# A change to a kernel

A Trainium2 kernel in raw Bass. Each change is traced through the code before it is run; then its result is given, and at the end why.

## The inputs

From the reference program:

~~~python
kernel_name = 'mk_conv_preact_d2_conv_nchw64_7ad1c0'
_drawn_inputs = setup_inputs
def setup_inputs(seed: int = 0):
    np.random.seed(seed)
    _w = jnp.asarray
    def _rec_inputs():
        import jax
        import jax.numpy as jnp
        _gk = jax.random.key(seed)
        x = -7.109e-05 + 0.9999 * jax.random.normal(jax.random.fold_in(_gk, 1), (16, 64, 256, 256), jnp.float32)
        return x
    x = _rec_inputs()
    def _L0_conv_setup():
        import jax, jax.numpy as jnp
        import numpy as np
        N_HEADS = 4
        key = jax.random.key(seed)
        k1, k2, k3 = jax.random.split(key, 3)
        x = jax.random.normal(k1, (16, 64, 256, 256), dtype=jnp.float32)
        weight_re = jax.random.normal(k2, (4, 16, 16, 32, 17), dtype=jnp.float32) * 0.01
        weight_im = jax.random.normal(k3, (4, 16, 16, 32, 17), dtype=jnp.float32) * 0.01
        bias = jnp.zeros((64, 1, 1), dtype=jnp.float32)
        return {'x': x, 'weight_re': weight_re, 'weight_im': weight_im, 'bias': bias}
    _L0_conv_all = _L0_conv_setup()
    _L0_conv_in = {k: v for k, v in _L0_conv_all.items() if k in ('weight_re', 'weight_im', 'bias', )}
    del _L0_conv_all
    def _L1_conv_setup():
        import jax, jax.numpy as jnp
        import numpy as np
        M_PER_GROUP = 16
        EPS = 0.001
        key = jax.random.key(seed)
        x = jax.random.normal(key, (32, 64, 64, 256), dtype=jnp.float32)
        return {'x': x}
    _L1_conv_all = _L1_conv_setup()
    _L1_conv_in = {k: v for k, v in _L1_conv_all.items() if k in ()}
    del _L1_conv_all
    return {
        "x": x,
        "L0_conv_weight_re": _L0_conv_in["weight_re"],
        "L0_conv_weight_im": _L0_conv_in["weight_im"],
        "L0_conv_bias": _L0_conv_in["bias"],
    }
def setup_inputs(seed=0):
    import zlib
    import numpy as np
    out = dict(_drawn_inputs(seed))
    spreads = {'L0_conv_bias': (0.0, 0.1)}
    factors = {'L0_conv_weight_re': 8.0, 'L0_conv_weight_im': 8.0}
    for name, (base, spread) in spreads.items():
        noise = np.random.default_rng([zlib.crc32(name.encode()), seed]).standard_normal(out[name].shape)
        drawn = base * np.exp(spread * noise) if base else spread * noise
        out[name] = jnp.asarray(drawn.astype(out[name].dtype))
    for name, factor in factors.items():
        out[name] = (out[name] * factor).astype(out[name].dtype)
    return out
~~~

## The kernel

This version passes the check below. Parts that the changes do not touch are left out, as marked.

~~~python
import concourse.bass as bass
from concourse import mybir
from contextlib import ExitStack
import numpy as np
P = 128
HEADS, HC = 4, 16
PAIRS = HC // 2
H = W = 256
KX, KY = 32, 17
KH, KW = 2 * KX, 2 * KY
KG, KA = 4, 8
AREA = H * W
GROUP = 2 * AREA
M = 16
BL = 32
# ... lines 16 to 22 stand in the diff
        out[name] = (at, at + n)
        at += n
    return out, at
def parts(a):
    out = []
    for _ in range(3):
        bits = a.astype(np.float32).view(np.uint32).astype(np.uint64)
        high = ((bits + 0x7FFF + ((bits >> 16) & 1)) & 0xFFFF0000).astype(np.uint32).view(np.float32)
        out.append(high)
        a = a.astype(np.float32) - high
    return out
def tables():
    where, n = columns()
    t = np.zeros((P, n), np.float64)
    def put(name, a, rows=slice(0, P)):
        t[rows, where[name][0]:where[name][1]] = a.reshape(a.shape[0], -1)
    th = 2 * np.pi / H
    hk = np.concatenate([np.cos(th * np.outer(np.arange(KX), np.arange(H))),
                         np.sin(th * np.outer(np.arange(KX), np.arange(H)))])
    wj = np.concatenate([np.cos(th * np.outer(np.arange(KY), np.arange(W))),
                         np.sin(th * np.outer(np.arange(KY), np.arange(W)))])
    cj = np.tile(np.where(np.arange(KY) == 0, 1.0, 2.0), 2) / AREA
    cj[KY] = 0.0
    par, chan, trig, i = np.unravel_index(np.arange(P), (2, 2, 2, NI))
    kx = 2 * i + par
    hk_row = hk[trig * KX + kx]
    put("hc", hk_row.reshape(2, 2, 2 * NI, H)[:, 0, :, 0:P].transpose(2, 0, 1))
    put("ew", wj.T.reshape(2, P, KW).transpose(1, 0, 2))
    hb = hk_row[:, None, :] * (chan[:, None] == np.arange(2))[:, :, None]
    put("hb", hb.reshape(P, 2 * H))
    put("e0", cj[:, None] * wj, slice(0, KW))
    put("e1", cj[:, None] * wj, slice(1, KW + 1))
    rot = np.zeros((P, P))
    for r in range(P):
        rot[r, r + NI if trig[r] == 0 else r - NI] = 1.0 if trig[r] == 0 else -1.0
    put("rot", rot)
    fold = np.zeros((P, KW + 1))
    fold[np.arange(KW + 1), np.arange(KW + 1)] = 1.0
    fold[KH + np.arange(KW + 1), np.arange(KW + 1)] = 1.0
    put("fold", fold)
    put("eye", np.eye(P))
    put("eye32", np.tile(np.eye(BL), (P // BL, 2)))
    dc = np.zeros((P, 1))
    dc[(kx == 0) & (trig == 0)] = 1.0
    put("dc", dc)
    norm = np.where(kx > 0, H / 2, np.where(trig == 0, H, 0))[:, None]
    put("hk", norm / (2 * H))
    put("hh", norm / 2)
    put("sgn", np.tile(np.repeat([-1.0, 1.0], HC), KG)[:, None])
# ... lines 72 to 78 stand in the diff
    put("mean", np.repeat(dc, P, 1) / GROUP)
    e = parts(cj[:, None] * wj)
    y = np.zeros((P, 2, W), np.float32)
    y[0:3 * KW, 0] = np.concatenate([e[0], e[0], e[0]])
    y[0:3 * KW, 1] = np.concatenate([e[1], e[2], e[1]])
    return np.concatenate([t.astype(np.float32), y.reshape(P, 2 * W)], 1)
class Chain:
    def __init__(self, eng, sem):
# ... lines 87 to 89 left out
    def __call__(self, ins):
        ins.then_inc(self.sem, 1)
# ... lines 92 to 98 left out
def whiten_kernel(nc, x, w_re, w_im, bias, table, out):
    f32, bf16 = mybir.dt.float32, mybir.dt.bfloat16
    ALU, ACT, AX = mybir.AluOpType, mybir.ActivationFunctionType, mybir.AxisListType
    B = x.shape[0]
    NU, NP = B * HEADS, B * HEADS * PAIRS
    ROWS = B * HEADS * HC * H
    DENOM = ROWS - 1.0
    where, ncols = columns()
    ds = bass.ds
    x_v = x.rearrange("b c (t p) w -> p (b c) t w", p=P)
    out_v = out.rearrange("b c (t p) w -> p (b c) t w", p=P)
    xh_d = nc.dram_tensor("xh_d", (NU, P, PAIRS, W), f32, kind="Internal").ap()
    gram_d = nc.dram_tensor("gram_d", (NU, P, PAIRS * 2 * BL), f32, kind="Internal").ap()
    spec_d = nc.dram_tensor("spec_d", (2, PAIRS, 2, NU, KX, KY), f32, kind="Internal").ap()
    conv_d = nc.dram_tensor("conv_d", (HEADS, B, 2, 2, KX, PAIRS, KY), f32, kind="Internal").ap()
    cov_d = nc.dram_tensor("cov_d", (P, 2, BL), f32, kind="Internal").ap()
    inv_d = nc.dram_tensor("inv_d", (2 * W // BL, M, M), f32, kind="Internal").ap()
    ctx = ExitStack()
    with ctx:
# ... lines 118 to 121 left out
        bank = [ctx.enter_context(nc.psum_tensor(f"bank{i}", [P, 512], f32)) for i in range(8)]
        tab = sb("tab", [P, ncols])
        reg1 = sb("reg1", [P, NP * KW])
        reg2 = sb("reg2", [P, max(NP * KW, 3 * 4352 + 2 * B * 136)])
        reg3 = sb("reg3", [P, max(NP * KY, 8192 + 512)])
        def T(name, rows=P):
            a, b = where[name]
            return tab[0:rows, a:b]
        def cut(reg, at, *shape):
            n = int(np.prod(shape))
            v = reg[:, at:at + n]
            if len(shape) > 1:
                names = [f"d{i}" for i in range(len(shape))]
                v = v.rearrange(f"p ({' '.join(names)}) -> p {' '.join(names)}",
                                **{k: s for k, s in zip(names[1:], shape[1:])})
            return v, at + n
# ... lines 138 to 151 stand in the diff
        cr, a = cut(reg3, a, 2, PAIRS, KH)
        x_re, _ = cut(reg3, 0, 16, 2, W)
        xh = sb("xh", [P, PAIRS, W])
        psu = sb("psu", [P, PAIRS, KY])
        xht = sb("xht", [P, 2, 2, P])
        gram = sb("gram", [P, PAIRS, 2 * BL])
        gmask = sb("gmask", [P, PAIRS, 2 * BL])
        ssq_part = sb("ssq_part", [P, NP])
        flat = lambda t: t.rearrange("p a b -> p (a b)")
        xh_f, xht_f, gmask_f = flat(xh[:, :, :]), xht[:, :, :, :].rearrange("p a b c -> p (a b c)"), flat(gmask[:, :, :])
        root_in, root_out = (xh_f[:, i * NP:i * NP + NP] for i in range(2))
        r0 = xh_f[:, 2 * 512:2 * 512 + NP]
        aug = xh_f[0:M, 3 * 512:4 * 512].rearrange("p (a b) -> p a b", a=M)
        step_ = xht_f[0:M, :].rearrange("p (a b) -> p a b", a=M)
        pick = gmask_f[:, 0:NP].rearrange("p (u n) -> p u n", n=PAIRS)
# ... lines 167 to 173 stand in the diff
        beta = sb("beta", [P, HEADS * PAIRS])
        qacc, a = cut(reg3, a, W + KW)
        gacc, a = cut(reg3, a, PAIRS * 2 * BL)
        R, a = cut(reg3, a, W)
        R = R[0:KW + 1]
        qt, qtp = sb("qt", [KW, KW + 1]), sb("qtp", [KW, P])
        cov, covg = sb("cov", [P, 2 * BL]), sb("covg", [P, 2 * BL])
        fac = sb("fac", [M, M])
        whit, msum, mwhit = sb("whit", [P, 2, P]), sb("msum", [P, 2, P]), sb("mwhit", [P, W])
        def half_words(a, n):
            return a.bitcast(bf16).rearrange("p (n w) -> p n w", n=n)
        o_sb, a = cut(reg1, 0, 4, 4, W) if NP >= 256 else cut(sb("o_buf", [P, 4096]), 0, 4, 4, W)
        big = reg1 if NP >= 256 else sb("p2_buf", [P, 7168])
        a = a if NP >= 256 else 0
        v_t, a = cut(big, a, 512)
# ... lines 189 to 192 left out
        ey = big[:, a + 1792:a + 2048].bitcast(bf16).rearrange("p (i w) -> p i w", i=2)
        a += 2048
        xt_sb, a = cut(big, a, 2, 2, 512)
        wr, a = cut(big, a, 2, 2, P)
        wp, a = cut(big, a, 2, 2, P)
        cs, a = cut(big, a, 4, 3, KW)
        names = """tab_in beta_in beta_zero
# ... lines 200 to 214 stand in the diff
                    vector=dict(v_split=2, xt_copied=2, d_copied=1, diag_done=1, rot_read=1, q_read=2, o_ready=4),
                    gpsimd=dict(gram_used=2, w_ready=2))
        START = {name: k for starts in HEAD.values() for name, k in starts.items()}
        S = {n: sem(n) for n in names}
        def nth(name, n):
            return S[name], START.get(name, 0) + n
        def head_start(eng, which):
            for name, k in HEAD[which].items():
                eng.sem_inc(S[name], k)
        block = ctx.enter_context(nc.Block())
        @block.sync
        def _(sp):
# ... lines 227 to 229 left out
            for c in range(2):
                sp.dma_start(beta[KX * c:KX * c + 1, :],
                             bias.rearrange("(n c) a b -> c (n a b)", c=2)[c:c + 1, :],
                             allow_slow_non_contiguous=True).then_inc(S["beta_in"], 16)
            def loads(u):
                for j in range(4):
                    sp.wait_ge(*nth(f"x_used{j}", u))
                    sp.dma_start(x_in[:, 4 * j:4 * j + 4], x_v[:, ds(u * HC + 4 * j, 4)]).then_inc(S[f"x_in{j}"], 16)
# ... lines 238 to 286 stand in the diff
            sp.dma_start(cov_d.rearrange("p a b -> p (a b)"), cov[:, :]).then_inc(S["cov_stored"], 16)
            sp.wait_ge(*nth("cov_stored", 16))
            for half in range(2):
                for s in range(2):
                    for q in range(4):
                        g = 8 * half + 4 * s + q
                        row = BL * q + M * s
                        sp.dma_start(aug[g:g + 1, :, 0:M],
                                     cov_d[row:row + M, half, M * s:M * s + M].unsqueeze(0)
# ... lines 296 to 300 left out
            for half in range(2):
                for s in range(2):
                    for q in range(4):
                        g = 8 * half + 4 * s + q
                        row = BL * q + M * s
                        sp.dma_start(whit[row:row + M, half, row:row + M], inv_d[g]).then_inc(S["whit_in"], 16)
            sp.wait_ge(*nth("ms_ready", 1))
            def load(t, j):
                sp.dma_start(x_re[:, 2 * j:2 * j + 2], x_v[:, ds(t * 8 + 2 * j, 2)]).then_inc(S[f"x_re_in{j}"], 16)
            def store(t, j):
                sp.wait_ge(*nth("o_ready", t * 8 + 2 * j + 2))
                sp.dma_start(out_v[:, ds(t * 8 + 2 * j, 2)],
# ... lines 313 to 325 left out
        def _(pe):
# ... lines 327 to 329 left out
            one = dict(start=True, stop=True)
            def products(u, q):
# ... lines 332 to 334 left out
                for half in range(2):
                    for c in range(2):
                        for t in range(2):
                            blk = x_in[:, 2 * q + c, t, P * half:P * half + P]
                            at = W * (q % 2) + P * half
                            ins = mm(bank[q // 2 % 2][:, at:at + P], blk, blk, start=c == 0 and t == 0 and half == 0,
                                     stop=c == 1 and t == 1, skip_group_check=True)
                if q % 2 == 1:
                    ins.then_inc(S["gram_mm"], 1)
# ... lines 344 to 346 left out
                for par in range(2):
                    for c in range(2):
                        row = KH * par + KX * c
                        ins = mm(bank[2 + q % 2][row:row + KX, 0:W], hc[:, par], halves[:, q % 2, par, c], **one)
                ins.then_inc(S["xh_mm"], 1)
            def transposes(u, q):
                pe.wait_ge(*nth("xt_copied", u * PAIRS + q - 1))
                pe.wait_ge(*nth("xh_copied", u * PAIRS + q + 1))
                for half in range(2):
                    ins = mm(bank[4 + q % 2][:, P * half:P * half + P], xh[:, q, P * half:P * half + P], T("eye"),
                             start=half == 0, stop=True, is_transpose=True, skip_group_check=True)
                ins.then_inc(S["xt_mm"], 1)
            def spectrum(u, q):
# ... lines 360 to 362 left out
                for half in range(2):
                    ins = mm(bank[6][:, KW * q:KW * q + KW], xht[:, q % 2, half], ew[:, half],
                             start=half == 0, stop=half == 1, skip_group_check=True)
                if q == PAIRS - 1:
                    ins.then_inc(S["d_mm"], 1)
                if q % 2 == 0:
                    ins.then_inc(S[f"x_used{q // 2}"], 1)
            def turned(u):
                pe.wait_ge(*nth("d_copied", u + 1))
                pe.wait_ge(*nth("rot_read", u))
                mm(bank[7][:, 0:PAIRS * KY].rearrange("p (n y) -> p n y", y=KY), T("rot"),
                   D[:, ds(u * PAIRS, PAIRS), KY:KW], **one).then_inc(S["rot_mm"], 1)
# ... lines 375 to 388 left out
            with pe.Fori(1, NU) as u:
                unit(u)
            transposes(NU - 1, PAIRS - 1)
            spectrum(NU - 1, PAIRS - 2)
            spectrum(NU - 1, PAIRS - 1)
            turned(NU - 1)
            pe.wait_ge(*nth("spectra_ready", 1))
            mm(bank[0][:, 0:NP], T("mean"), D[:, :, 0], **one).then_inc(S["stat_mm"], 1)
            mm(bank[1][:, 0:NP], T("ones"), ssq_part[:, :], **one).then_inc(S["stat_mm"], 1)
            for h in range(HEADS):
                pe.wait_ge(*nth("signed", h + 1))
                for a in range(KA):
                    for part, (y0, y1) in enumerate(((0, 9), (9, KY))):
                        n = h * 2 * KA + 2 * a + part
                        if n >= 2:
                            pe.wait_ge(*nth("mode_act", n - 1))
                            pe.wait_ge(*nth("mode_dve", n - 1))
                        for y in range(y0, y1):
                            for g in range(KG):
                                r = slice(32 * g, 32 * g + 32)
                                ins = mm(bank[2 * g + part][32 * g:32 * g + B, 32 * (y - y0):32 * (y - y0) + 32],
                                         modes_in[r, h % 2, :, KY * a + y],
                                         weights[r, h % 2, :, :, KY * a + y].rearrange("p r o -> p (r o)"), **one)
                        ins.then_inc(S["mode_mm"], 1)
            pe.wait_ge(*nth("conv_in", 16 * 8 * HEADS))
            with pe.Fori(0, NP // 32) as t:
                for e in range(2):
                    pe.wait_ge(*nth("rot2_act", t * 2))
                    mm(bank[2 + e][:, 0:16 * KY], T("rot"),
                       CTf[:, ds(t * 32 + 16 * e, 16)].rearrange("p n y -> p (n y)"), **one).then_inc(S["rot2_mm"], 1)
            pe.wait_ge(*nth("c_ready", 1))
            mm(bank[0][:, 0:NP], T("mean"), C[:, :, 0], **one).then_inc(S["m1_mm"], 1)
            pe.wait_ge(*nth("var_ready", 1))
# ... lines 422 to 434 stand in the diff
            pe.wait_ge(*nth("qt_ready", 1))
            mm(bank[1][0:KW + 1, 0:W], T("fold"), qacc[:, 0:W], start=True, stop=False)
            mm(bank[1][0:KW + 1, 0:W], qt[:, :], T("e0", KW), start=False, stop=True).then_inc(S["r_mm"], 1)
            pe.wait_ge(*nth("r_ready", 1))
            for half in range(2):
                for j in range(4):
                    w0 = P * half + BL * j
                    dst = bank[2][BL * j:BL * j + BL, BL * half:BL * half + BL]
                    e1 = T("e1", KW + 1)[:, w0:w0 + BL]
                    mm(dst, R[:, w0:w0 + BL], e1, start=half == 0, stop=False, skip_group_check=True)
                    mm(dst, e1, R[:, w0:w0 + BL], start=False, stop=False, skip_group_check=True)
                    ins = mm(dst, sneg[0:1, w0:w0 + BL], R[0:1, w0:w0 + BL], start=False, stop=True,
                             skip_group_check=True)
            ins.then_inc(S["cov_mm"], 1)
            for half in range(2):
                ins = mm(bank[3][:, P * half:P * half + P], R[0:1, P * half:P * half + P], T("ones", 1), start=half == 0,
                         stop=True, skip_group_check=True)
            ins.then_inc(S["ms_mm"], 1)
            pe.wait_ge(*nth("ms_ready", 1))
            pe.wait_ge(*nth("whit_in", 16 * 16))
            for half in range(2):
                ins = mm(bank[4][:, P * half:P * half + P], msum[:, half], whit[:, half], start=half == 0, stop=True,
                         skip_group_check=True)
            ins.then_inc(S["mw_mm"], 1)
            pe.wait_ge(*nth("mw_ready", 1))
            def expand(t, q):
                pe.wait_ge(*nth("cs_ready", t * 4 + q + 1))
                pe.wait_ge(*nth("v_split", t * 4 + q - 1))
                mm(bank[q % 2][0:3 * KW, :], cs[:, q].rearrange("p a b -> p (a b)"), T("hb"),
                   **one).then_inc(S["v_mm"], 1)
            def turn(t, q):
                pe.wait_ge(*nth(f"x_re_in{q}", t * 16 + 16))
                for half in range(2):
                    pe.wait_ge(*nth("xt2_copied", t * 8 + 2 * q + half - 1))
                    for c in range(2):
                        for r in range(2):
                            mm(bank[2 + half][:, H * c + P * r:H * c + P * r + P],
                               x_re[:, 2 * q + c, r, P * half:P * half + P], T("eye"), start=c == 0 and r == 0,
                               stop=False, is_transpose=True, skip_group_check=True)
                    pe.wait_ge(*nth("v_split", t * 4 + q + 1))
                    cols = slice(P * half, P * half + P)
                    mm(bank[2 + half][:, :], ey[0:3 * KW, 0, cols], v_1[0:3 * KW, q % 2],
                       start=False, stop=False, skip_group_check=True)
                    mm(bank[2 + half][:, :], ey[0:3 * KW, 1, cols], v_2[0:3 * KW, q % 2],
                       start=False, stop=True, skip_group_check=True).then_inc(S["xt2_mm"], 1)
            def whitened(t, q):
# ... lines 481 to 483 left out
                for c in range(2):
                    pe.wait_ge(*nth("o_ready", t * 8 + 2 * q + c - 3))
                    for r in range(2):
                        for half in range(2):
                            ins = mm(bank[4 + 2 * e + c][:, W * r + P * half:W * r + P * half + P],
                                     xt_sb[:, e, half, H * c + P * r:H * c + P * r + P], wp[:, e, half],
                                     start=r == 0 and half == 0, stop=True, skip_group_check=True)
                            if c == 0 and r == 0 and half == 0:
                                ins.then_inc(S[f"x_re_used{q}"], 1)
                    ins.then_inc(S["o_mm"], 1)
# ... lines 494 to 516 left out
        def _(act):
            head_start(act, "scalar")
            copy = lambda o, i, **k: nc.scalar.activation(o, i, ACT.Copy, **k)
            def spectra_out(u):
                act.wait_ge(*nth("rot_read", u + 1))
                for par in range(2):
                    for c in range(2):
                        for s in range(2):
                            row = KH * par + KX * c + NI * s
                            act.dma_start(spec_d[s, :, c, ds(u, 1), par:KX:2].rearrange("n u k y -> k (n u) y"),
                                          psu[row:row + NI]).then_inc(S["ps_stored"], 16)
            def unit(u, first=False):
                for q in range(PAIRS):
# ... lines 530 to 534 left out
                    copy(xh[:, q], bank[2 + q % 2][:, 0:W]).then_inc(S["xh_copied"], 1)
                    if q % 2 == 1:
# ... lines 537 to 541 left out
                        for i in range(4):
                            r = slice(BL * i, BL * i + BL)
                            ins = copy(gram[r, 2 * j:2 * j + 2].rearrange("p n (f b) -> p (n f) b", f=2),
                                       bank[j % 2][r, :].rearrange("p (n b) -> p n b", b=P)[:, :, BL * i:BL * i + BL])
                        ins.then_inc(S["gram_copied"], 1)
                    if q % 4 == 3:
                        j = q // 4
                        act.wait_ge(*nth("xh_copied", u * PAIRS + q + 1))
                        act.dma_start(xh_d[ds(u, 1), :, 4 * j:4 * j + 4].rearrange("u p a w -> (u p) a w"),
                                      xh[:, 4 * j:4 * j + 4]).then_inc(S[f"xh_out{j}"], 16)
                act.wait_ge(*nth("gram_copied", u * 4 + 4))
                act.dma_start(gram_d[ds(u, 1)].rearrange("u p a -> (u p) a"),
                              flat(gram[:, :, :])).then_inc(S["gram_out"], 16)
            unit(0, first=True)
            with act.Fori(1, NU) as u:
                unit(u)
# ... lines 558 to 566 stand in the diff
                            ins = copy(modes_out[32 * g:32 * g + B, :, a, :, y0:y1],
                                       bank[2 * g + part][32 * g:32 * g + B, 0:32 * (y1 - y0)].rearrange(
                                           "p (y r n) -> p r n y", r=4, n=PAIRS))
                        ins.then_inc(S["mode_act"], 1)
            with act.Fori(0, NP // 32) as t:
                for e in range(2):
                    act.wait_ge(*nth("rot2_mm", t * 2 + e + 1))
                    copy(C[:, ds(t * 32 + 16 * e, 16), KY:KW],
                         bank[2 + e][:, 0:16 * KY].rearrange("p (n y) -> p n y", y=KY),
                         scale=-1.0).then_inc(S["rot2_act"], 1)
# ... lines 577 to 580 left out
            copy(msum[:, :, :].rearrange("p a b -> p (a b)"), bank[3][:, 0:W]).then_inc(S["ms_ready"], 1)
            root(act, 3, root_in[0:M, 0:M])
            act.wait_ge(*nth("mw_mm", 1))
            copy(mwhit[:, :], bank[4][:, 0:W], scale=1.0 / ROWS).then_inc(S["mw_ready"], 1)
            def scaled(t, q):
                act.wait_ge(*nth("w_ready", t * 4 + q - 1))
                copy(wr[:, q % 2].rearrange("p a b -> p (a b)"), flat(whit[:, :, :]),
                     scale=r1[:, ds(t * 4 + q, 1)]).then_inc(S["w_scaled"], 1)
            def high(t, q):
                act.wait_ge(*nth("v_mm", t * 4 + q + 1))
# ... lines 591 to 595 left out
            def four(t, last=False):
                for q in range(4):
                    act.wait_ge(*nth("o_mm", t * 8 + 2 * q - 2))
                    for half in range(2):
                        act.wait_ge(*nth("xt2_mm", t * 8 + 2 * q + half + 1))
# ... lines 601 to 615 left out
        def _(pool):
# ... lines 617 to 619 left out
            pool.sem_inc(S["beta_zero"], 1)
            pch(nc.gpsimd.memset(whit[:, :, :], 0.0))
            pool.sem_inc(S["whit_zero"], 1)
            with pool.Fori(0, NU) as u:
                for q in range(PAIRS):
                    if q % 2 == 0:
                        pool.wait_ge(*nth(f"x_in{q // 2}", u * 16 + 16))
                    pool.wait_ge(*nth("xh_mm", u * PAIRS + q - 1))
# ... lines 628 to 633 stand in the diff
            with pool.Fori(0, NU // 2) as t:
                pch.enter(t, 4)
                for e in range(2):
                    pool.wait_ge(*nth(f"gram_in{e}", t * 16 + 16))
                    g3 = lambda a: a.rearrange("p (n b) -> p n b", b=2 * BL)
                    pch(nc.gpsimd.tensor_tensor(
                        out=g3(gram_w), in0=g3(gram_in[:, e]),
                        in1=r1sq[:, ds((t * 2 + e) * PAIRS, PAIRS)].unsqueeze(2).to_broadcast([P, PAIRS, 2 * BL]),
                        op=ALU.mult))
                    pch(nc.gpsimd.tensor_tensor(out=gacc, in0=gacc, in1=gram_w, op=ALU.add))
                    pool.sem_inc(S["gram_used"], 1)
            pch.leave(NU // 2)
# ... lines 646 to 648 left out
            def spectrum_of(t, q):
                pool.wait_ge(*nth("v_mm", t * 4 + q - 3))
                nc.gpsimd.tensor_copy(cs[:, q], C[:, ds(t * 4 + q, 1)].to_broadcast([P, 3, KW])
                                      ).then_inc(S["cs_ready"], 1)
            def four(t, last=False):
                for q in range(4):
# ... lines 655 to 658 left out
                    pool.wait_ge(*nth("o_mm", t * 8 + 2 * q - 2))
                    nc.gpsimd.tensor_tensor(out=wp[:, e], in0=wr[:, e],
                                            in1=T("eye").unsqueeze(1).to_broadcast([P, 2, P]),
                                            op=ALU.add).then_inc(S["w_ready"], 1)
# ... lines 663 to 668 left out
        def _(dve):
# ... lines 670 to 672 left out
            def inverse_root(n, r, a):
                dve.sem_inc(S["root_wanted"], 1)
# ... lines 675 to 682 left out
            def halves_sum(u, q):
# ... lines 684 to 686 left out
                v.tensor_tensor(out=halves[:, q % 2, 0], in0=x_in[:, 2 * q:2 * q + 2, 0],
                                in1=x_in[:, 2 * q:2 * q + 2, 1], op=ALU.add).then_inc(S["sum_made"], 1)
            def xt_copy(u, q):
                dve.wait_ge(*nth("xt_mm", u * PAIRS + q + 1))
                v.tensor_copy(xht[:, q % 2].rearrange("p a b -> p (a b)"),
                              bank[4 + q % 2][:, 0:W]).then_inc(S["xt_copied"], 1)
# ... lines 693 to 696 left out
            def diagonal(u):
# ... lines 698 to 700 left out
                dve.sem_inc(S["diag_done"], 1)
# ... lines 702 to 719 left out
            def turned(u):
                dve.wait_ge(*nth("rot_mm", u + 1))
                dve.wait_ge(*nth("ps_stored", 16 * 8 * u))
                v.tensor_tensor(out=psu[:, :, :], in0=bank[7][:, 0:PAIRS * KY].rearrange("p (n y) -> p n y", y=KY),
                                in1=D[:, ds(u * PAIRS, PAIRS), 0:KY], op=ALU.add).then_inc(S["rot_read"], 1)
            unit(0, first=True)
            with dve.Fori(1, NU) as u:
                ch.enter(u - 1, 2)
                unit(u)
            ch.leave(NU - 1)
            xt_copy(NU - 1, PAIRS - 1)
            diagonal(NU - 1)
            diagonal_sum(NU - 1)
            spectrum_kept(NU - 1)
            turned(NU - 1)
            dve.wait_ge(*nth("d_copied", NU))
            dve.sem_inc(S["spectra_ready"], 1)
            for n in ("xh_out0", "xh_out1", "gram_out"):
                dve.wait_ge(*nth(n, 16 * NU))
            dve.wait_ge(*nth("stat_mm", 2))
            ch(v.tensor_copy(m0[:, :], bank[0][:, 0:NP]))
            ch(v.tensor_copy(ssq[:, :], bank[1][:, 0:NP]))
            ch(v.tensor_tensor(out=tmp[:, :], in0=m0[:, :], in1=m0[:, :], op=ALU.mult))
            ch(v.scalar_tensor_tensor(out=r0[:, :], in0=ssq[:, :], scalar=1.0 / GROUP, in1=tmp[:, :],
                                      op0=ALU.mult, op1=ALU.subtract))
            ch(v.tensor_scalar(root_in[:, :], r0[:, :], EPS_GN, None, ALU.add))
            inverse_root(1, r0[:, :], root_in[:, :])
            for src, dst in ((m0[:, :], m0_row), (r0, r0_row)):
                ch(v.tensor_tensor(out=pick, in0=src.rearrange("p (u n) -> p u n", n=PAIRS),
                                   in1=T("pick").unsqueeze(1).to_broadcast([P, NU, PAIRS]), op=ALU.mult))
                ch(v.tensor_reduce(out=dst, in_=pick, axis=AX.X, op=ALU.add))
            ch(v.tensor_scalar(m0_row, m0_row, T("dcrow"), None, ALU.mult))
            def sign(h):
                dve.wait_ge(*nth(f"weights_in{h % 2}", (h // 2 + 1) * (16 * 32)))
                ch(v.tensor_scalar(weights[:, h % 2, 1], weights[:, h % 2, 1], T("sgn"), None, ALU.mult))
                dve.wait_ge(*nth(f"modes_in_in{h % 2}", (h // 2 + 1) * 16 * KG))
                mi = modes_in[:, h % 2]
                ch(v.tensor_tensor(out=mi[:, :, 0], in0=mi[:, :, 0], in1=m0_row[:, h:NU:HEADS], op=ALU.add))
                ch(v.tensor_tensor(out=mi, in0=mi, in1=r0_row[:, h:NU:HEADS].unsqueeze(2).to_broadcast(
                    [P, B, KA * KY]), op=ALU.mult))
# ... lines 760 to 768 stand in the diff
                        dve.wait_ge(*nth("mode_mm", h * 2 * KA + 2 * a + part + 1))
                        for g in range(2, 4):
                            ins = v.tensor_copy(modes_out[32 * g:32 * g + B, :, a, :, y0:y1],
                                                bank[2 * g + part][32 * g:32 * g + B, 0:32 * (y1 - y0)].rearrange(
# ... lines 773 to 779 stand in the diff
            ch(v.scalar_tensor_tensor(out=b0, in0=beta[:, :].unsqueeze(1).to_broadcast([P, B, HEADS * PAIRS]),
                                      scalar=float(AREA), in1=b0, op0=ALU.mult, op1=ALU.add))
            dve.wait_ge(*nth("rot2_act", NP // 16))
            dve.sem_inc(S["c_ready"], 1)
            dve.wait_ge(*nth("m1_mm", 1))
# ... lines 785 to 801 stand in the diff
            ch(v.memset(qacc, 0.0))
            ch(v.memset(cr.rearrange("p a b c -> p (a b c)"), 0.0))
            dve.sem_inc(S["r1_ready"], 1)
            with dve.Fori(0, NU // 2) as t:
                ch.enter(t, 8)
                for e in range(2):
                    n = ds((t * 2 + e) * PAIRS, PAIRS)
                    dve.wait_ge(*nth("q_mm", t * 2 + e - 1))
                    ch(v.tensor_scalar(crs[:, e, :, W:W + KW], C[:, n], T("hh"), None, ALU.mult))
                    ch(v.tensor_tensor(out=cr[:, e, :, 1:KW + 1], in0=C[:, n],
                                       in1=r1sq[:, n].unsqueeze(2).to_broadcast([P, PAIRS, KW]), op=ALU.mult))
                    ch(v.tensor_scalar(cr[:, e, :, 0], r1[:, n], T("dc"), None, ALU.mult))
                    dve.sem_inc(S["cr_ready"], 1)
                for e in range(2):
                    dve.wait_ge(*nth("q_mm", t * 2 + e + 1))
                    ch(v.tensor_tensor(out=qacc, in0=bank[2 + e][:, 0:W + KW], in1=qacc, op=ALU.add))
                    dve.sem_inc(S["q_read"], 1)
            ch.leave(NU // 2)
            dve.sem_inc(S["qacc_ready"], 1)
            dve.wait_ge(*nth("act_chain", 1))
            ch(v.tensor_tensor(out=qt[:, :], in0=qtp[:, 0:KW + 1], in1=qtp[:, KH:KH + KW + 1], op=ALU.add))
            ch(v.tensor_scalar(qt[:, 0:1], qt[:, 0:1], 2.0, None, ALU.mult))
            dve.sem_inc(S["qt_ready"], 1)
            dve.wait_ge(*nth("r_mm", 1))
            ch(v.tensor_copy(R[:, :], bank[1][0:KW + 1, 0:W]))
            ch(v.tensor_scalar(sneg[:, :], R[0:1, :], -1.0 / ROWS, None, ALU.mult))
            dve.sem_inc(S["r_ready"], 1)
            dve.wait_ge(*nth("gram_used", NU))
            ch(v.tensor_reduce(out=covg[:, :], in_=gacc.rearrange("p (n b) -> p b n", b=2 * BL), axis=AX.X,
                               op=ALU.add))
            dve.wait_ge(*nth("cov_mm", 1))
            ch(v.tensor_tensor(out=cov[:, :], in0=bank[2][:, 0:2 * BL], in1=covg[:, :], op=ALU.add))
            ch(v.tensor_scalar(cov[:, :], cov[:, :], (1.0 - EPS_W) / DENOM / DENOM, None, ALU.mult))
            ch(v.scalar_tensor_tensor(out=cov[:, :], in0=T("eye32"), scalar=EPS_W / DENOM, in1=cov[:, :],
                                      op0=ALU.mult, op1=ALU.add))
            dve.sem_inc(S["cov_ready"], 1)
# ... lines 838 to 841 left out
            for j in range(M - 1):
                n = M - 1 - j
                ch(v.reciprocal(fac[:, 0:1], aug[:, j, j:j + 1]))
                ch(v.tensor_scalar(fac[:, 1:1 + n], aug[:, j + 1:M, j], fac[:, 0:1], None, ALU.mult))
# ... lines 846 to 852 left out
            dve.sem_inc(S["inv_ready"], 1)
            dve.wait_ge(*nth("mw_ready", 1))
            def split(t, q):
# ... lines 856 to 859 left out
                v.scalar_tensor_tensor(out=v_t[r], in0=v_h[r, e], scalar=T("cut1", 3 * KW), in1=bank[e][r, :],
                                       op0=ALU.mult, op1=ALU.add).then_inc(S["v_rest"], 1)
                dve.wait_ge(*nth("xt2_mm", 2 * n - 2))
# ... lines 863 to 865 left out
                v.scalar_tensor_tensor(out=v_1[r, e], in0=v_m[r, 0], scalar=T("cut2", 3 * KW), in1=v_t[r],
                                       op0=ALU.mult, op1=ALU.add).then_inc(S["v_split"], 1)
            def result(t, q):
                dve.wait_ge(*nth(f"out_stored{q}", t * 16))
                for c in range(2):
                    dve.wait_ge(*nth("o_mm", t * 8 + 2 * q + c + 1))
                    v.scalar_tensor_tensor(
# ... lines 873 to 876 left out
                        op0=ALU.add, op1=ALU.subtract).then_inc(S["o_ready"], 1)
# ... lines 878 to 910 left out
~~~

## The check

Each version is built for the chip and then run in the instruction-level simulator with its race detector on. The run must end, and the outputs must be finite and agree with the reference within bounds. A version can fail by a data race, a semaphore race, a deadlock, NaN or inf, wrong values, a read of memory that it has not written, or a refusal by the build. The simulator fills memory that was never written with NaN and refuses most reads of bytes that still belong to an earlier tile.

## Change 1, to the kernel above

~~~diff
--- before.py
+++ after.py
@@ -16,7 +16,7 @@
 EPS_GN, EPS_W = 1e-5, 1e-3
 NI = KX // 2
 COLS = dict(cut1=1, cut2=1, hc=KH, ew=2 * KW, hb=2 * H, e0=W, e1=W, rot=P, fold=KW + 1, eye=P, eye32=2 * BL, dc=1, hk=1, hh=1,
-            sgn=1, dcrow=1, pick=PAIRS, weigh=KW, ones=P, mean=P)
+            sgn=1, dcrow=1, pick=PAIRS, ones=P, mean=P)
 def columns():
     at, out = 0, {}
     for name, n in COLS.items():
@@ -72,7 +72,6 @@
     rows = np.arange(P)
     put("dcrow", np.where(rows < HC, -float(AREA), 0.0)[:, None])
     put("pick", (rows[:, None] // 2 % PAIRS == np.arange(PAIRS)).astype(float))
-    put("weigh", np.tile(2 * cj, (P, 1)))
     put("ones", np.ones((P, P)))
     put("cut1", np.repeat([0.0, -1.0, -1.0], KW)[:, None], slice(0, 3 * KW))
     put("cut2", np.repeat([0.0, 0.0, -1.0], KW)[:, None], slice(0, 3 * KW))
@@ -138,14 +137,16 @@
         hc = T("hc").rearrange("p (a k) -> p a k", a=2)
         ew = T("ew").rearrange("p (t j) -> p t j", t=2)
         D, _ = cut(reg1, 0, NP, KW)
-        halves, _ = cut(reg2, 0, 2, 2, 2, W)
         C, _ = cut(reg2, 0, NP, KW)
         weights, a = cut(reg2, 0, 2, 2, HC, KA * KY)
         modes_in, a = cut(reg2, a, 2, B, KA * KY)
+        halves, _ = cut(reg2, a, 2, 2, 2, W)
         modes_out, a = cut(reg2, a, 4, KA, PAIRS, KY)
         x_in, _ = cut(reg3, 0, 16, 2, W)
         CTf, _ = cut(reg3, 0, NP, KY)
         CT = CTf.rearrange("p (b h c) k -> p b h c k", h=HEADS, c=PAIRS)
+        VN = min(64, NP // 2)
+        work, _ = cut(reg3, 0, 2, VN, KW)
         crs, a = cut(reg3, 0, 2, PAIRS, W + KW)
         gram_in, a = cut(reg3, a, 2, PAIRS * 2 * BL)
         gram_w, a = cut(reg3, a, PAIRS * 2 * BL)
@@ -167,7 +168,6 @@
         m0_row, r0_row = xht_f[:, 0:NU], xht_f[:, NU:2 * NU]
         ey_f = xh_f[:, 2 * 512:3 * 512]
         sneg = xht_f[0:1, 0:W]
-        work = gmask_f[:, 0:15 * KW].rearrange("p (a b) -> p a b", b=KW)
         inv = gmask_f[0:M, 0:M * M].rearrange("p (a b) -> p a b", a=M)
         m0, ssq, tmp = sb("m0", [P, NP]), sb("ssq", [P, NP]), sb("tmp", [P, NP])
         m1, r1, r1sq = m0, ssq, ssq_part
@@ -200,15 +200,15 @@
             x_in0 x_in1 x_in2 x_in3 x_used0 x_used1 x_used2 x_used3 gram_mm gram_copied sum_made diff_made xh_mm xh_copied xt_mm xt_copied d_mm d_copied
             xh_out0 xh_out1 gram_out diag_done dve_chain act_chain pool_chain pe_chain
             spectra_ready stat_mm rot_mm rot_read root_wanted root_done ps_ready ps_stored
-            modes_in_in0 modes_in_in1 weights_in0 weights_in1 signed mode_mm mode_act mode_dve conv_stored conv_in
-            rot2_mm rot2_act c_ready m1_mm var_ready var_mm r1_ready
-            crs_in0 crs_in1 gram_in0 gram_in1 cr_ready q_mm q_read gram_used
+            modes_in_in0 modes_in_in1 weights_in0 weights_in1 signed mode_mm mode_act mode_dve conv_stored0 conv_stored1 conv_in
+            rot2_mm rot2_act c_ready m1_mm var_base var_prod var_ready var_mm r1_ready
+            crs_in00 crs_in01 crs_in10 crs_in11 gram_in0 gram_in1 cr_ready q_half q_mm q_read gram_used
             qacc_ready qt_mm qt_ready r_mm r_ready cov_mm cov_ready cov_stored aug_in inv_ready inv_stored whit_zero whit_in
             ms_mm ms_ready mw_mm mw_ready
             cs_ready w_scaled w_ready x_re_in0 x_re_in1 x_re_in2 x_re_in3 v_mm ey_in ey_ready v_high v_rest v_mid v_split xt2_mm xt2_copied o_mm o_ready x_re_used0 x_re_used1 x_re_used2 x_re_used3
             out_stored0 out_stored1 out_stored2 out_stored3""".split()
         HEAD = dict(sync={},
-                    tensor=dict(x_used0=1, x_used1=1, x_used2=1, x_used3=1, q_mm=2, v_mm=4, xt2_mm=4, o_mm=4,
+                    tensor=dict(x_used0=1, x_used1=1, x_used2=1, x_used3=1, q_half=2, q_mm=2, v_mm=4, xt2_mm=4, o_mm=4,
                                 x_re_used0=1, x_re_used1=1, x_re_used2=1, x_re_used3=1, xh_mm=2),
                     scalar=dict(ps_stored=1, xh_copied=2, gram_copied=2, rot2_act=1, xt2_copied=2, xh_out0=1,
                                 xh_out1=1, gram_out=1, out_stored0=1, out_stored1=1, out_stored2=1, out_stored3=1),
@@ -238,49 +238,66 @@
             loads(0)
             with sp.Fori(1, NU) as u:
                 loads(u)
+            def weights_load(h):
+                for g in range(KG):
+                    for s in range(2):
+                        for r in range(2):
+                            row = 32 * g + HC * s
+                            src = (w_re, w_im)[(s + r) % 2][h, :, :, KA * g:KA * g + KA, 0:KY].rearrange(
+                                "i (n c) k y -> c i n (k y)", c=2)
+                            for c in range(2):
+                                sp.dma_start(weights[row:row + HC, h % 2, r, PAIRS * c:PAIRS * c + PAIRS],
+                                             src[c]).then_inc(S[f"weights_in{h % 2}"], 16)
+            def modes_load(h):
+                for g in range(KG):
+                    sp.dma_start(modes_in[32 * g:32 * g + 32, h % 2],
+                                 spec_d[:, :, :, h:NU:HEADS, KA * g:KA * g + KA].rearrange(
+                                     "s n c b k y -> (s n c) b (k y)")).then_inc(S[f"modes_in_in{h % 2}"], 16)
+            def conv_store(h, part):
+                sp.wait_ge(*nth("mode_act", h * 2 * KA + KA * (part + 1)))
+                sp.wait_ge(*nth("mode_dve", h * 2 * KA + KA * (part + 1)))
+                for g in range(KG):
+                    for r in range(2):
+                        kx = KA * g + KA // 2 * part
+                        sp.dma_start(conv_d[h, :, :, r, kx:kx + KA // 2].rearrange("b c k n y -> b c (k n y)"),
+                                     modes_out[32 * g:32 * g + B, 2 * r:2 * r + 2,
+                                               KA // 2 * part:KA // 2 * part + KA // 2].rearrange(
+                                         "p c k n y -> p c (k n y)")).then_inc(S[f"conv_stored{part}"], 16)
+            weights_load(0)
+            weights_load(1)
+            sp.wait_ge(*nth("ps_stored", 16 * 8 * NU))
+            modes_load(0)
+            modes_load(1)
             for n in ("xh_out0", "xh_out1", "gram_out"):
                 sp.wait_ge(*nth(n, 16 * NU))
-            sp.wait_ge(*nth("ps_stored", 16 * 8 * NU))
-            for h in range(HEADS + 1):
-                if h < HEADS:
-                    if h >= 2:
-                        sp.wait_ge(*nth("mode_mm", (h - 1) * 2 * KA))
-                    for g in range(KG):
-                        sp.dma_start(modes_in[32 * g:32 * g + 32, h % 2],
-                                     spec_d[:, :, :, h:NU:HEADS, KA * g:KA * g + KA].rearrange(
-                                         "s n c b k y -> (s n c) b (k y)")).then_inc(S[f"modes_in_in{h % 2}"], 16)
-                        for s in range(2):
-                            for r in range(2):
-                                row = 32 * g + HC * s
-                                src = (w_re, w_im)[(s + r) % 2][h, :, :, KA * g:KA * g + KA, 0:KY].rearrange(
-                                    "i (n c) k y -> c i n (k y)", c=2)
-                                for c in range(2):
-                                    sp.dma_start(weights[row:row + HC, h % 2, r, PAIRS * c:PAIRS * c + PAIRS],
-                                                 src[c]).then_inc(S[f"weights_in{h % 2}"], 16)
-                if h >= 1:
-                    sp.wait_ge(*nth("mode_act", h * 2 * KA))
-                    sp.wait_ge(*nth("mode_dve", h * 2 * KA))
-                    for g in range(KG):
+            for h in range(HEADS):
+                if 1 <= h < HEADS - 1:
+                    sp.wait_ge(*nth("mode_mm", h * 2 * KA))
+                    weights_load(h + 1)
+                    modes_load(h + 1)
+                for part in range(2):
+                    conv_store(h, part)
+                for part in range(2):
+                    sp.wait_ge(*nth(f"conv_stored{part}", (h + 1) * (16 * 2 * KG)))
+                for par in range(2):
+                    for c in range(2):
                         for r in range(2):
-                            sp.dma_start(conv_d[h - 1, :, :, r, KA * g:KA * g + KA].rearrange("b c k n y -> b c (k n y)"),
-                                         modes_out[32 * g:32 * g + B, 2 * r:2 * r + 2].rearrange(
-                                             "p c k n y -> p c (k n y)")).then_inc(S["conv_stored"], 16)
-                    sp.wait_ge(*nth("conv_stored", h * (16 * 2 * KG)))
-                    for par in range(2):
-                        for c in range(2):
-                            for r in range(2):
-                                row = KH * par + KX * c + NI * r
-                                sp.dma_start(CT[row:row + NI, :, h - 1].rearrange("p b c k -> p b (c k)"),
-                                             conv_d[h - 1, :, c, r, par:KX:2].rearrange("b k n y -> k b (n y)")
-                                             ).then_inc(S["conv_in"], 16)
+                            row = KH * par + KX * c + NI * r
+                            sp.dma_start(CT[row:row + NI, :, h].rearrange("p b c k -> p b (c k)"),
+                                         conv_d[h, :, c, r, par:KX:2].rearrange("b k n y -> k b (n y)")
+                                         ).then_inc(S["conv_in"], 16)
             sp.wait_ge(*nth("c_ready", 1))
             sp.dma_start(ey_f, table[:, ncols:ncols + 2 * W]).then_inc(S["ey_in"], 16)
+            sp.wait_ge(*nth("var_ready", 1))
             with sp.Fori(0, NU // 2) as t:
                 for e in range(2):
-                    sp.wait_ge(*nth("q_mm", t * 2 + e - 1))
+                    for part in range(2):
+                        sp.wait_ge(*nth(("q_half", "q_mm")[part], t * 2 + e - 1))
+                        n = slice(4 * part, 4 * part + 4)
+                        sp.dma_start(crs[:, e, n, 0:W],
+                                     xh_d[ds(t * 2 + e, 1), :, n].rearrange("u p a w -> (u p) a w")
+                                     ).then_inc(S[f"crs_in{e}{part}"], 16)
                     sp.wait_ge(*nth("gram_used", t * 2 + e - 1))
-                    sp.dma_start(crs[:, e, :, 0:W], xh_d[ds(t * 2 + e, 1)].rearrange("u p a w -> (u p) a w")
-                                 ).then_inc(S[f"crs_in{e}"], 16)
                     sp.dma_start(gram_in[:, e], gram_d[ds(t * 2 + e, 1)].rearrange("u p a -> (u p) a")
                                  ).then_inc(S[f"gram_in{e}"], 16)
             sp.wait_ge(*nth("cov_ready", 1))
@@ -422,13 +439,16 @@
             mm(bank[1][:, 0:NP], T("ones"), tmp[:, :], **one).then_inc(S["var_mm"], 1)
             with pe.Fori(0, NU // 2) as t:
                 for e in range(2):
-                    pe.wait_ge(*nth(f"crs_in{e}", t * 16 + 16))
                     pe.wait_ge(*nth("cr_ready", t * 2 + e + 1))
                     pe.wait_ge(*nth("q_read", t * 2 + e - 1))
                     for q in range(PAIRS):
+                        if q % 4 == 0:
+                            pe.wait_ge(*nth(f"crs_in{e}{q // 4}", t * 16 + 16))
                         c = q % 2
                         ins = mm(bank[2 + e][KH * c:KH * c + KH, 0:W + KW], cr[:, e, q], crs[:, e, q],
                                  start=q < 2, stop=q >= PAIRS - 2)
+                        if q == 3:
+                            ins.then_inc(S["q_half"], 1)
                     ins.then_inc(S["q_mm"], 1)
             pe.wait_ge(*nth("qacc_ready", 1))
             nc.tensor.transpose(bank[0][0:KW, 0:P], qacc[:, W:W + KW], T("eye")).then_inc(S["qt_mm"], 1)
@@ -558,9 +578,9 @@
             spectra_out(NU - 1)
             root(act, 1, root_in[:, :])
             for h in range(HEADS):
-                if h >= 1:
-                    act.wait_ge(*nth("conv_stored", h * (16 * 2 * KG)))
                 for a in range(KA):
+                    if h >= 1 and a % 4 == 0:
+                        act.wait_ge(*nth(f"conv_stored{a // 4}", h * (16 * 2 * KG)))
                     for part, (y0, y1) in enumerate(((0, 9), (9, KY))):
                         act.wait_ge(*nth("mode_mm", h * 2 * KA + 2 * a + part + 1))
                         for g in range(2):
@@ -628,6 +648,10 @@
                     nc.gpsimd.tensor_tensor(out=halves[:, q % 2, 1], in0=x_in[:, 2 * q:2 * q + 2, 0],
                                             in1=x_in[:, 2 * q:2 * q + 2, 1],
                                             op=ALU.subtract).then_inc(S["diff_made"], 1)
+            for i in range(NP // VN):
+                pool.wait_ge(*nth("var_base", i + 1))
+                nc.gpsimd.tensor_tensor(out=work[:, i % 2], in0=work[:, i % 2], in1=C[:, VN * i:VN * i + VN],
+                                        op=ALU.mult).then_inc(S["var_prod"], 1)
             pool.wait_ge(*nth("r1_ready", 1))
             pch(nc.gpsimd.memset(gacc, 0.0))
             pch.enter(None, 0)
@@ -760,9 +784,9 @@
                 dve.sem_inc(S["signed"], 1)
             sign(0)
             for h in range(HEADS):
-                if h >= 1:
-                    dve.wait_ge(*nth("conv_stored", h * (16 * 2 * KG)))
                 for a in range(KA):
+                    if h >= 1 and a % 4 == 0:
+                        dve.wait_ge(*nth(f"conv_stored{a // 4}", h * (16 * 2 * KG)))
                     if a == 4 and h + 1 < HEADS:
                         sign(h + 1)
                     for part, (y0, y1) in enumerate(((0, 9), (9, KY))):
@@ -773,7 +797,8 @@
                                                     "p (y r n) -> p r n y", r=4, n=PAIRS))
                         ins.then_inc(S["mode_dve"], 1)
             dve.wait_ge(*nth("conv_in", 16 * 8 * HEADS))
-            dve.wait_ge(*nth("conv_stored", HEADS * 16 * 2 * KG))
+            for part in range(2):
+                dve.wait_ge(*nth(f"conv_stored{part}", HEADS * 16 * 2 * KG))
             ch(v.tensor_copy(C[:, :, 0:KY], CTf))
             dve.wait_ge(*nth("beta_in", 32))
             b0 = C[:, :, 0].rearrange("p (b n) -> p b n", n=HEADS * PAIRS)
@@ -785,17 +810,24 @@
             ch(v.tensor_tensor(out=m1[:, :], in0=bank[0][:, 0:NP], in1=m0[:, :], op=ALU.add))
             ch(v.tensor_scalar(tmp[:, :], m1[:, :], T("dc"), -float(AREA), ALU.mult, ALU.mult))
             ch(v.tensor_tensor(out=C[:, :, 0], in0=C[:, :, 0], in1=tmp[:, :], op=ALU.add))
-            for n in range(0, NP, 15):
-                s = slice(n, min(n + 15, NP))
-                k = s.stop - s.start
-                wk = work[:, 0:k]
-                ch(v.scalar_tensor_tensor(out=wk, in0=C[:, s], scalar=T("hk"), in1=D[:, s], op0=ALU.mult, op1=ALU.add))
-                ch(v.tensor_tensor(out=wk, in0=wk, in1=C[:, s], op=ALU.mult))
-                ch(v.tensor_tensor(out=wk, in0=wk, in1=T("weigh").unsqueeze(1).to_broadcast([P, k, KW]), op=ALU.mult))
-                ch(v.tensor_reduce(out=tmp[:, s], in_=wk, axis=AX.X, op=ALU.add))
+            ch(v.memset(C[:, :, KY], 0.0))
+            def var_sum(i):
+                dve.wait_ge(*nth("var_prod", i + 1))
+                ch(v.tensor_reduce(out=tmp[:, VN * i:VN * i + VN], in_=work[:, i % 2], axis=AX.X, op=ALU.add))
+                ch(v.scalar_tensor_tensor(out=tmp[:, VN * i:VN * i + VN], in0=work[:, i % 2, :, 0], scalar=-0.5,
+                                          in1=tmp[:, VN * i:VN * i + VN], op0=ALU.mult, op1=ALU.add))
+            for i in range(NP // VN):
+                s = slice(VN * i, VN * i + VN)
+                ch(v.scalar_tensor_tensor(out=work[:, i % 2], in0=C[:, s], scalar=T("hk"), in1=D[:, s],
+                                          op0=ALU.mult, op1=ALU.add))
+                dve.sem_inc(S["var_base"], 1)
+                if i >= 1:
+                    var_sum(i - 1)
+            var_sum(NP // VN - 1)
             dve.sem_inc(S["var_ready"], 1)
             dve.wait_ge(*nth("var_mm", 1))
-            ch(v.tensor_tensor(out=r1[:, :], in0=bank[1][:, 0:NP], in1=ssq[:, :], op=ALU.add))
+            ch(v.scalar_tensor_tensor(out=r1[:, :], in0=bank[1][:, 0:NP], scalar=4.0 / AREA, in1=ssq[:, :],
+                                      op0=ALU.mult, op1=ALU.add))
             ch(v.tensor_scalar(root_in[:, :], r1[:, :], 1.0 / GROUP, EPS_GN, ALU.mult, ALU.add))
             inverse_root(2, r1[:, :], root_in[:, :])
             ch(v.tensor_tensor(out=r1sq[:, :], in0=r1[:, :], in1=r1[:, :], op=ALU.mult))
~~~

### Trace

1. The diff, in order.
 - Table column `weigh` and its `put` go.
 - `halves` moves in reg2 from offset 0 to the offset after `modes_in`. `work` moves from `gmask` to reg3 offset 0 as `[2, VN, KW]`.
 - Semaphores: `conv_stored` becomes `conv_stored0/1`; `crs_in0/1` become four; `var_base`, `var_prod` and `q_half` are new, with `q_half=2` in the tensor head start.
 - Sync queue: early weight and mode loads, conv stores in two parts, a `var_ready` wait, and crs loads in two parts.
 - PE: crs waits at q=0 and q=4, and a `q_half` increment at q=3.
 - ACT and DVE: conv_stored waits per half of `a`.
 - Pool: eight products for the variance.
 - DVE: `memset(C[:, :, KY])`, a pipelined variance, and the factor 4/AREA.

2. Layout of reg2, with B=16 and NP=512. `weights` is 2·2·16·136 = 8704 words, 0..8704. `modes_in` is 2·16·136 = 4352, 8704..13056. `halves` is 2048, 13056..15104. `modes_out` also begins at 13056 (the tuple of `halves` is dropped into `_`) and ends at 17408, exactly the size of reg2. Does the early `weights_load(0)` hit live data? In the unit phase the printed cuts put only `halves` in reg2, now above 13056, so both weight slots and both mode slots are free.

3. `halves` shares bytes with `modes_out`. The first `modes_out` writes by ACT and DVE follow `mode_mm`, which the PE issues after every `products` matmul. The Trainium skill (TensorE: Matmul & The Clock Gate) states that matmuls start and complete in program order. So every read of `halves` is finished.

4. Weight and mode slots. `weights_load` issues 4·2·2·2 = 32 DMAs, 512 counts; DVE waits `(h//2+1)*(16*32)`. `modes_load` issues 4 DMAs, 64 counts; DVE waits 64, then 128. At h=1 the sync queue waits for mode_mm 16 (head 0 finished) and loads head 2 into slot 0; at h=2 it waits for 32 and loads head 3 into slot 1. DVE met the earlier count before `signed`, and `signed` precedes those matmuls, so the second increments cannot meet the first wait. `spec_d` is read only after `ps_stored` reaches 128·NU above its head start.

5. Conv stores. Mode counts are 16 per head. Part 0 waits h·16+8, which is a=0..3 complete; part 1 waits h·16+16. Shapes: `modes_out[rows, 2r:2r+2, 4part:4part+4]` gives 16×2×544 and `conv_d[h, :, :, r, kx:kx+4]` gives 16×2×544, with kx = 8g+4·part. Each part posts 8 DMAs, 128 counts a head, matching `h * (16 * 2 * KG)`. At h=1, a=0, ACT and DVE wait conv_stored0 ≥ 128 and write a=0..3 while part 1 of head 0 may still be read: a=4..7, disjoint bytes. At a=4 they wait conv_stored1 ≥ 128. The next increments of either semaphore need mode counts that come after those waits. On h=3 both parts end at 512, which DVE awaits.

6. Can this ring lock up? DVE at h=1, a=4 enters `sign(2)`, needing head 2's loads. The sync queue issued them after mode_mm 16 and after both parts of head 0, none of which needs DVE to be past h=0. It then waits for mode counts 24, which precede a=4. At h=2 the load of head 3 needs mode_mm 32, and head 1's stores and CT loads are already issued. `sign(1)` finds its data loaded at the start. No cycle.

7. `work` is 2·64·34 = 4352 words at reg3 0, over `CTf`. Readers of `CTf`: the DVE copy, which is chained, and the PE rotations; DVE waits rot2_act for NP//16 = 32 before going on, so those are done. Next tenant: `crs`, 0..4640, filled by DMA. The added `sp.wait_ge(*nth("var_ready", 1))` stands before the first fill, and var_ready follows the last `var_sum`. DVE's and Pool's own later writes to reg3 come after that or after `r1_ready`.

8. The variance ring, 8 trips. i=0: DVE writes slot 0, var_base 1. i=1: writes slot 1, var_base 2, then waits var_prod 1 and reduces slot 0. i=2: rewrites slot 0 after that reduce. i=7: slot 1, then var_sum(6), then var_sum(7) awaiting var_prod 8. Pool waits i+1 before its product and reads a C that DVE no longer writes; the ACT-written columns are ordered through DVE's rot2_act wait. Is it relevant that consecutive Pool instructions do not order the cores? The two slots alternate, and reuse passes through DVE. Both operands are fp32 in SBUF, legal on GPSIMD. The body of `Chain` is left out; its use followed by `sem_inc` is the pattern of the printed code.

9. Values. Old weights `2*cj`: 2/AREA at column 0, 0 at KY, 4/AREA elsewhere. New: sum minus 0.5·column 0, times 4/AREA, with C[KY]=0 making that product zero. Exact match. Does zeroing C[KY] alter later users? `e0`, `e1` and the final split tables carry cj[KY]=0, and sin(0)=0 besides, so row KY contributes nothing; the Gram path keeps `1+KY` against a zero row of e1. The mean uses column 0. The affine at `r1` reads one PSUM input, and `ssq` is the same buffer in place, elementwise.

10. crs pipeline. Sync waits q_half or q_mm at START 2 + 2t+e−1: t=0 wants 1 and 2, met at once. Unit 2 wants 3, so one real increment: unit 0 past q=3, allowing pairs 0..3 to be overwritten while pairs 4..7 are read. Unit 63 wants 64, meaning 62 units finished, the last with slot 1. The PE waits crs_in{e}0 before q=0 and crs_in{e}1 before q=4, each 16(t+1), one DMA a semaphore in flight. Its q_half increment follows the wait on crs_in{e}0, so counts do not mix. DVE's tail columns W..W+KW still wait q_mm and lie outside the DMA's 0:W. gram loads keep their gram_used wait.

11. Stragglers. Names `crs_in00..11` match the f-strings. The table shrinks by 34 columns, and `ncols` follows it in kernel and host. No removed name is used in the printed lines. Semaphores remain under the 256 on the core, of which some are reserved, and the regions do not grow.

12. Nothing found leads to a failure. The riskiest new access is `work` over reg3, closed behind by the rot2_act wait and ahead by sync's `var_ready` wait. Second is the half-slot crs refill, closed by q_half at q=3 with in-order matmul completion. The forecast is that the version passes.

Verdict before the run: it passes the check (chance of passing: 91 in 100).

### Result

The version passed the check.

## Why change 1 passed

A near version failed with a data race:

~~~text
RaceCondition: Single-core race (core 0)
WRITE(reg3) without proper synchronization with prior op WRITE(reg3) that updates crs_in00 to 16, but this WRITE only waited on crs_in00 >= 0. The prior op is SDMA packets on HWDGE queue of SP (qSPDynamicHW) engines 0,1,2,3,4,5,6,7,8,9,10,11,12,13,14,15 (#500 on engine 0).
Prior Instruction I-391 :  SP DMACopy out=[dt.float32@reg3_set:[[8704, 128], [290, 4], [1, 256]], R64[SP_bcreg0_lo:SP_bcreg0_hi]] in=[dt.float32@xh_d_set:R[SP_tmp_389][[2048, 128], [256, 4], [1, 256]], R64[SP_bcreg0_lo:SP_bcreg0_hi]] queue=qSPDynamicHW mode=Copy oob_is_err=True cce_op=AluOpType.bypass single_packet=False ant_dge_precooked=True  update:S[crs_in00]+=16
[cut]
~~~

From that version to this one:

~~~diff
--- before.py
+++ after.py
@@ -289,4 +289,5 @@
             sp.wait_ge(*nth("c_ready", 1))
             sp.dma_start(ey_f, table[:, ncols:ncols + 2 * W]).then_inc(S["ey_in"], 16)
+            sp.wait_ge(*nth("var_ready", 1))
             with sp.Fori(0, NU // 2) as t:
                 for e in range(2):
~~~

The risky point is reg3 offset 0. Change 1 moves `work` there from `gmask_f`, and `crs` starts at the same offset. `work` is 2·64·34 = 4352 words a partition, `crs` is 2·8·290 = 4640. In the old kernel the `crs` loads could start after `c_ready`, because the variance scratch lay elsewhere.

Now `c_ready` precedes the whole variance loop, and the first two slots' waits on `q_half` and `q_mm` are met by the head start of 2. Only `sp.wait_ge(*nth("var_ready", 1))` keeps the loads behind the last `var_sum`, which itself waits for Pool's last `var_prod`.

The near version lacks exactly that line. Its message names the prior write as the SP DMA from `xh_d_set` into reg3, pattern `[290, 4], [1, 256]`, updating `crs_in00`: the first half of `crs` slot 0. The later write waited only for `crs_in00 >= 0`. The message is cut before naming it; likely it is DVE's first `scalar_tensor_tensor` into `work[:, i % 2]`. DVE and Pool never wait on `crs_in00` in the variance loop.

The deciding rule, two writes to the same bytes need an order, comes from the message. The Trainium skill's DMA page adds that data is known to have landed only at the full semaphore count.

On a chip. No chip run of this version is shown, and a pass in the simulator leaves that open.

The trace in hindsight. The forecast was right, and the cause it named is the real one. Step 7 decided it: it lays `work` over reg3 from 0, makes `crs` the next tenant, and closes the overlap with the `var_ready` wait; step 12 ranks this access first. Step 8 supplies the other half, that `var_sum(7)` awaits var_prod 8, so `var_ready` covers Pool too.

Recounted: 4352 and 4640 words, 8 trips, unit 63 waiting for 64 with 62 real increments, 512 counts per conv store part.

Step 8 rested on the left-out body of `Chain`. Step 3 takes the readers of `halves` to be in `products`, whose surroundings are partly left out. The pass settles both for the simulator only.

To carry over. When scratch moves onto a region that a DMA refills later, check that the issuing queue waits for the scratch's last use. A wait that covered the region's former tenant, or a ring wait already met by its head start, does not order the first refill.
